# A change to a kernel

A Trainium2 kernel in raw Bass. Each change is traced through the code before it is run; then its result is given, and at the end why.

## The inputs

From the reference program:

~~~python
kernel_name = 'mk_adj_resnorm_d2_adj_512_10e2f9'
_drawn_inputs = setup_inputs
def setup_inputs(seed: int = 0):
    np.random.seed(seed)
    _w = jnp.asarray
    def _rec_inputs():
        import jax
        import jax.numpy as jnp
        _gk = jax.random.key(seed)
        x = -0.0005207 + 1.001 * jax.random.normal(jax.random.fold_in(_gk, 1), (16, 1024, 512), jnp.float32)
        _w = (1.0 + jnp.arange(1024, dtype=jnp.float32)) ** -0.5
        _w = _w / _w.mean()
        _pij = jnp.clip(0.015625 * _w[:, None] * _w[None, :], 0.0, 1.0)
        _a = jax.random.uniform(jax.random.fold_in(_gk, 2), (16, 1024, 1024)) < _pij
        _a = jnp.logical_or(_a, jnp.eye(1024, dtype=bool))
        _af = _a.astype(jnp.float32)
        adj = _af
        return x, adj
    x, adj = _rec_inputs()
    def _L0_gnn_setup():
        import jax, jax.numpy as jnp
        import numpy as np
        N = 4096
        F_IN = 512
        UNITS = 64
        HEADS = 8
        NEG_BIG = -10000000000.0
        key = jax.random.key(seed)
        ks = jax.random.split(key, 7)
        X = jax.random.normal(ks[0], (1, N, F_IN), dtype=jnp.float32)
        A = (jax.random.uniform(ks[1], (1, N, N)) < 0.008).astype(jnp.float32)
        A = jnp.maximum(A, jnp.eye(N, dtype=jnp.float32)[None])
        glorot = lambda k, shp: jax.random.uniform(k, shp, jnp.float32, -1.0, 1.0) * jnp.sqrt(6.0 / (shp[-2] + shp[-1]))
        W = glorot(ks[2], (HEADS, F_IN, UNITS))
        b = jnp.zeros((HEADS, UNITS), dtype=jnp.float32)
        a_self = glorot(ks[3], (HEADS, UNITS, 1))[..., 0]
        a_neigh = glorot(ks[4], (HEADS, UNITS, 1))[..., 0]
        return {'X': X, 'A': A, 'W': W, 'b': b, 'a_self': a_self, 'a_neigh': a_neigh}
    _L0_gnn_all = _L0_gnn_setup()
    _L0_gnn_in = {k: v for k, v in _L0_gnn_all.items() if k in ('W', 'b', 'a_self', 'a_neigh', )}
    del _L0_gnn_all
    def _L1_gnn_setup():
        import jax, jax.numpy as jnp
        import numpy as np
        EPS = 1e-06
        key = jax.random.key(seed)
        k1, k2, k3 = jax.random.split(key, 3)
        B, N, F, O = (8, 4096, 512, 512)
        x = jax.random.normal(k1, (B, N, F), dtype=jnp.float32)
        adj = jax.random.uniform(k2, (B, N, N), dtype=jnp.float32)
        W = jax.random.normal(k3, (O, 2 * F), dtype=jnp.float32) * (1.0 / np.sqrt(2 * F))
        return {'x': x, 'adj': adj, 'W': W}
    _L1_gnn_all = _L1_gnn_setup()
    _L1_gnn_in = {k: v for k, v in _L1_gnn_all.items() if k in ('W', )}
    del _L1_gnn_all
    return {
        "x": x,
        "adj": adj,
        "L0_gnn_W": _L0_gnn_in["W"],
        "L0_gnn_b": _L0_gnn_in["b"],
        "L0_gnn_a_self": _L0_gnn_in["a_self"],
        "L0_gnn_a_neigh": _L0_gnn_in["a_neigh"],
        "L1_gnn_W": _L1_gnn_in["W"],
    }
def setup_inputs(seed=0):
    import zlib
    import numpy as np
    out = dict(_drawn_inputs(seed))
    spreads = {'L0_gnn_b': (0.0, 0.1)}
    factors = {}
    for name, (base, spread) in spreads.items():
        noise = np.random.default_rng([zlib.crc32(name.encode()), seed]).standard_normal(out[name].shape)
        drawn = base * np.exp(spread * noise) if base else spread * noise
        out[name] = jnp.asarray(drawn.astype(out[name].dtype))
    for name, factor in factors.items():
        out[name] = (out[name] * factor).astype(out[name].dtype)
    return out
~~~

## The kernel

This version passes the check below. Parts that the changes do not touch are left out, as marked.

~~~python
from contextlib import ExitStack
import concourse.bass as bass
from concourse import mybir
F32 = mybir.dt.float32
F32R = mybir.dt.float32r
BF16 = mybir.dt.bfloat16
F16 = mybir.dt.float16
F8 = mybir.dt.float8e4
U16 = mybir.dt.uint16
ALU = mybir.AluOpType
ACT = mybir.ActivationFunctionType
AX = mybir.AxisListType
P = 128
LN_EPS = 1e-5
DEG_EPS = 1e-6
# ... lines 16 to 21 left out
EDGE = 0x00C0
UPPER_UNIT = 2.0 ** -9
LOWER_UNIT = -2.0
class Signal:
    def __init__(self, sem, per_batch):
        self.sem, self.per_batch = sem, per_batch
    def at(self, batch, count):
        assert 0 < count <= self.per_batch
        return batch * self.per_batch + count
def gat_sage_kernel(nc, x, adj, gat_w, gat_b, gat_self, gat_neigh, sage_w, out):
    B, N, D = x.shape
    H, _, U = gat_w.shape
    T = N // P
    KC = D // P
    HALF = T // 2
    U1 = U + 1
    HU = H * U
    SC = 2 * H
    BANK = 512
    TPB = BANK // P
    QPB = 3
    GROUPS = (T + QPB - 1) // QPB
# ... lines 44 to 54 stand in the diff
    FIRST, SECOND = slice(0, HALF), slice(HALF, T)
    CHAIN = 4 + 4 * T
    with ExitStack() as ctx:
        def sb(name, shape, dt):
            return ctx.enter_context(nc.sbuf_tensor(name, shape, dt))
# ... lines 60 to 66 stand in the diff
        w0l = sb("w0l", [P, KC, HU], F32R)
        wah_wide = sb("wah_wide", [P, (KC - 1) * SC + P], F32R)
        wal_wide = sb("wal_wide", [P, (KC - 1) * SC + P], F32R)
        wah, wal = (w[:, 0:KC * SC].rearrange("p (c n) -> p c n", c=KC) for w in (wah_wide, wal_wide))
        w1h = sb("w1h", [P, 2 * KC, D], F32R)
        w1l = sb("w1l", [P, 2 * KC, D], F32R)
        xs = sb("xs", [P, T, D], F32)
        x1_parts = sb("x1_parts", [P, 2, T, D], F16)
# ... lines 75 to 80 left out
        packed = [parts_at(0), parts_at(2 * T * D - PARTS * PART)]
        val = [[words[:, i, :, :, 0:U1] for i in range(PARTS)] for words in packed]
        val32 = sb("val32", [P, 2, 2, T, U1], F32)
        upper_halves = val32[:].rearrange("p s k t u -> p (s k t u)").bitcast(BF16).rearrange(
            "p (s k t u z) -> p s k t u z", s=2, k=2, t=T, z=2)[:, :, :, :, :, 1]
        lower = sb("lower", [P, T, U1], F32)
# ... lines 87 to 96 stand in the diff
            return words.bitcast(F8).rearrange("p (n k) -> p k n", k=2)[:, 1]
        sc_row = sb("sc_row", [SC, N], F32)
        s_bc = sb("s_bc", [P, 2, N], F32)
        x1t_h = sb("x1t_h", [P, KC, P], F32R)
        x1t_l = sb("x1t_l", [P, KC, P], F32R)
        step = sb("step", [P, STEP_SLOTS, N], U16)
        tail_x = step[:, :, :].rearrange("p s n -> p (s n)").bitcast(F32).rearrange("p (t d) -> p t d", t=HALF)
        mask = sb("mask", [P, MASK_SLOTS, N], U16)
        sc_nat = sb("sc_nat", [P, T, SC], F32)
        nmax16 = sb("nmax16", [SC, 2], F32)
        diag_first = sb("diag_first", [SC, SC], F32)
        diag16 = sb("diag16", [SC, SC], F32)
        nmax = sb("nmax", [P, SC], F32)
# ... lines 110 to 123 left out
        sd1 = sb("sd1", [P, 2], F32)
        rs1 = sb("rs1", [P, 2], F32)
        degc = sb("degc", [P, T], F32)
        warm = sb("warm", [P, 1], F32)
        deg_sum = sb("deg_sum", [P, T], F32)
        eps = sb("eps", [P, 2], F32)
# ... lines 130 to 140 stand in the diff
            "p (c n) -> p c n", c=KC)
        a_bc = z
        prod = y_out
        wa32 = sb("wa32", [P, KC, SC], F32)
        sage_raw = xs[:, :, :].rearrange("p t d -> p (t d)").rearrange("p (c f) -> p c f", c=KC)
        six = ctx.enter_context(nc.psum_tensor("six", [P, 6 * BANK], F32))
        bank = [six[:, k * BANK:(k + 1) * BANK] for k in range(6)]
        pair = ctx.enter_context(nc.psum_tensor("pair", [P, 2 * BANK], F32))
        bank += [pair[:, 0:BANK], pair[:, BANK:2 * BANK]]
        w_in = [sem(f"w_in{k}") for k in range(4)]
        pool_const, consts = sem("pool_const"), sem("consts")
        w_ready, w1_ps, w1_hi, w1_lo, wa_step = (
            sem("w_ready"), sem("w1_ps"), sem("w1_hi"), sem("w1_lo"), sem("wa_step"))
# ... lines 154 to 172 stand in the diff
        sc_f32 = signal("sc_f32", 2)
        nat_ps = signal("nat_ps", 1)
        nat_sb = signal("nat_sb", 1)
        first_max = signal("first_max", 1)
        first_diag = signal("first_diag", 1)
        diag_ok = signal("diag_ok", 1)
# ... lines 179 to 196 left out
        deg_row = signal("deg_row", T)
# ... lines 198 to 208 left out
        agg_ps = signal("agg_ps", 2 * KC)
# ... lines 210 to 218 left out
        res_ok = signal("res_ok", T)
        ln1_mv = signal("ln1_mv", T)
        ln1_sd = signal("ln1_sd", T)
        y_ok = signal("y_ok", T)
        def rows(v):
            return v.rearrange("h u -> (h u)").partition_broadcast(P)
# ... lines 225 to 231 stand in the diff
        block = ctx.enter_context(nc.Block())
        @block.sync
        def _(sp):
            for c in range(KC):
                sp.dma_start(w_raw[:, c, :].rearrange("p (h u) -> p h u", h=H),
                             gat_w[:, col(c), :].rearrange("h p u -> p h u")).then_inc(w_in[0], 16)
            for t in range(HALF):
                sp.dma_start(lead_x[:, t, :], x[0, t * P:(t + 1) * P, :]).then_inc(lead_in[t].sem, 16)
            sp.dma_start(a_bc[:, 0, :], rows(gat_self)).then_inc(w_in[1], 16)
            sp.dma_start(a_bc[:, 1, :], rows(gat_neigh)).then_inc(w_in[1], 16)
            sp.dma_start(bias_bc[:, :], rows(gat_b)).then_inc(w_in[2], 16)
            sp.dma_start(sage_raw, sage_w.rearrange("(c p) f -> p c f", p=P)).then_inc(w_in[3], 16)
            sp.sem_inc(y_stored[0], 16)
            sp.sem_inc(y_stored[1], 16)
            def load_x(b, t):
                sp.dma_start(xs[:, t, :], x[b, t * P:(t + 1) * P, :]).then_inc(x_in[t].sem, 16)
            def load_lead(b, t):
                sp.dma_start(lead_x[:, t, :], x[b, t * P:(t + 1) * P, :]).then_inc(lead_in[t].sem, 16)
# ... lines 250 to 261 stand in the diff
            def store_scores(b, i):
                sp.wait_ge(sc_f32.sem, sc_f32.at(b, i + 1))
                half = slice(i * HALF * P, (i + 1) * HALF * P)
                sp.dma_start(s_dram[:, half], sc_row[0:H, half]).then_inc(s_stored.sem, 16)
            def load_scores(b, h):
                if h >= 2:
                    sp.wait_ge(stepped.sem, stepped.at(b, (h - 1) * T))
                sp.dma_start(s_bc[:, h % 2], s_dram[h].partition_broadcast(P)).then_inc(s_in[h % 2].sem, 16)
            def first_scores(b):
                store_scores(b, 1)
# ... lines 272 to 282 stand in the diff
            for s in range(2):
# ... lines 284 to 303 stand in the diff
                        s = h - 3
                        sp.wait_ge(xt_ps.sem, xt_ps.at(b + 1, 2 * s + 2))
                        stand(sp)
                        load_adj(b + 1, s)
                sp.wait_ge(masked.sem, masked.at(b, H * T))
                stand(sp)
                for t in range(HALF, T):
# ... lines 311 to 327 stand in the diff
                load_scores(B - 1, h)
            for t in range(T):
                store_y(B - 1, t)
            for s in range(2):
                sp.wait_ge(y_stored[s], 16 * (B * T // 2 + 1))
        @block.gpsimd
        def _(pool):
            pool.memset(ident[:], 0.0).then_inc(pool_const, 1)
            pool.wait_ge(pool_const, 1)
# ... lines 337 to 343 stand in the diff
            pool.memset(wah_wide[:].bitcast(F32), 0.0).then_inc(consts, 1)
            pool.memset(wal_wide[:].bitcast(F32), 0.0).then_inc(consts, 1)
            with pool.Fori(0, B) as b:
                def norm(t):
                    if t >= 2:
                        pool.wait_ge(ln0_sum.sem, ln0_sum.at(b, t - 1))
                    pool.tensor_tensor(z[:, t % 2].rearrange("p (h u) -> p h u", h=H), feat[:, t, :, 0:U],
                                       rden[:, t, :].unsqueeze(2).broadcast_to([P, H, U]),
                                       ALU.mult).then_inc(ln0_norm.sem, 1)
# ... lines 353 to 368 left out
        def _(act):
            def copy(o, i, scale=1.0):
                return act.activation(o, i, ACT.Copy, scale=scale)
            for c in range(2 * KC):
                act.wait_ge(w1_ps, c + 1)
                copy(w1h[:, c, :], bank[c % 2][:]).then_inc(w1_hi, 1)
            def x_high(b, t):
# ... lines 376 to 392 stand in the diff
                    if g >= STEP_SLOTS:
                        act.wait_ge(masked.sem, masked.at(b, g - STEP_SLOTS + 1))
                    if jt == 0:
                        loaded = s_in[h % 2]
                        act.wait_ge(loaded.sem, loaded.at(b, 16 * (h // 2 + 1)))
                        stand(act)
                    act.activation(step[:, g % STEP_SLOTS], s_bc[:, h % 2], ACT.Sigmoid, scale=STEP,
                                   bias=n_step[:, jt, h:h + 1]).then_inc(stepped.sem, 1)
                def weight_exp(o, a, k):
                    act.wait_ge(weights_in.sem, weights_in.at(b, 3))
                    act.activation(o, a[:], ACT.Exp, scale=k).then_inc(weights.sem, 1)
                def pack_first_head(tiles):
                    act.wait_ge(val_rest.sem, val_rest.at(b, 1 if tiles.stop == HALF else 2))
                    for i in range(2):
                        copy(packed[0][:, i, :, tiles, 0:U1],
                             upper_halves[:, i, :, tiles]).then_inc(val_packed.sem, 1)
                def pack_head(h):
                    act.wait_ge(val_rest.sem, val_rest.at(b, h + 2))
                    copy(packed[h % 2][:, 0:2].rearrange("p s k t u -> p (s k t) u")[:, :, 0:U1],
# ... lines 412 to 417 left out
                pack_first_head(FIRST)
                for g in range(H * T):
# ... lines 420 to 426 left out
                    if more and g - 9 in TURN_AT:
                        if g - 9 == TURN_AT[0]:
                            act.wait_ge(ft_ps.sem, ft_ps.at(b, T))
                        x_high(b + 1, TURN_AT.index(g - 9))
                def x1_parts_of(t):
                    act.wait_ge(ln0_nb.sem, ln0_nb.at(b, t + 1))
                    act.activation(x1h[:, t, :], xs[:, t, :], ACT.Identity, bias=nb[:, t:t + 1],
                                   scale=rs[:, t:t + 1]).then_inc(x1_hi.sem, 1)
                    act.wait_ge(x1_hi.sem, x1_hi.at(b, t + 1))
                    act.activation(xs[:, t, :], xs[:, t, :], ACT.Identity, bias=nb[:, t:t + 1],
                                   scale=rs[:, t:t + 1]).then_inc(x1_ok.sem, 1)
                def x1t_high(t):
# ... lines 439 to 441 left out
                    copy(x1t_h[:], bank[5][:].rearrange("p (k n) -> p k n", k=KC)).then_inc(x1t_hi.sem, 1)
                for t in range(T):
                    act.wait_ge(ln0_mv.sem, ln0_mv.at(b, t + 1))
                    act.activation(sd[:, t:t + 1], mv[:, t, 1:2], ACT.Sqrt, bias=eps[:, 0:1],
                                   scale=1.0 / X1_SCALE ** 2).then_inc(ln0_sd.sem, 1)
                    x1_parts_of(t)
                    if more and t == 1:
# ... lines 449 to 451 left out
                def agg_high(half):
                    for f in range(KC):
                        act.wait_ge(agg_ps.sem, agg_ps.at(b, half * KC + f + 1))
                        copy(trh[:, f, :], bank[AGG_BANKS[half][f]][:]).then_inc(aggt_hi.sem, 1)
                def by_degree(t):
# ... lines 457 to 461 left out
                    copy(o2s[:, t % 2], bank[2][:], rdeg[:, t:t + 1]).then_inc(o2_sb.sem, 1)
                def ln1_root(t):
                    act.wait_ge(ln1_mv.sem, ln1_mv.at(b, t + 1))
                    act.activation(sd1[:, t % 2:t % 2 + 1], mv1[:, t % 2, 1:2], ACT.Sqrt,
                                   bias=eps[:, 1:2]).then_inc(ln1_sd.sem, 1)
                agg_high(0)
                x1t_high(1)
                for t in range(T):
                    if more and t >= HALF + 1:
# ... lines 471 to 477 stand in the diff
                    if t == HALF - 1:
                        agg_high(1)
                    if t + 2 < T:
                        x1t_high(t + 2)
                    if t >= 1:
# ... lines 483 to 491 stand in the diff
            score_rows(0, 0)
# ... lines 493 to 500 stand in the diff
        @block.vector
        def _(dve):
            dve.wait_ge(w_in[0], 16 * KC)
            dve.tensor_copy(w0h[:], w_raw).then_inc(w_ready, 1)
            dve.wait_ge(w_ready, 1)
            dve.tensor_tensor(w0l[:], w_raw, w0h[:].bitcast(F32), ALU.subtract).then_inc(w_ready, 1)
            dve.wait_ge(w_in[1], 32)
            dve.wait_ge(consts, N_CONST)
            n = 0
            for c in range(KC):
                for k in range(2):
                    dve.tensor_tensor(prod[:, 0], w_raw[:, c, :], a_bc[:, k, :], ALU.mult).then_inc(wa_step, 1)
# ... lines 513 to 521 left out
            for c in range(2 * KC):
                dve.wait_ge(w1_hi, c + 1)
                dve.tensor_tensor(w1l[:, c, :], bank[c % 2][:], w1h[:, c, :].bitcast(F32),
                                  ALU.subtract).then_inc(w1_lo, 1)
            def value_parts(b, h, tiles=slice(0, T)):
                count = 1 if tiles.stop == HALF else h + 2
                n = tiles.stop - tiles.start
                whole, rest = val32[:, 0, :, tiles], val32[:, 1, :, tiles]
# ... lines 530 to 534 left out
                dve.tensor_tensor(whole, feat[:, tiles, h, :].unsqueeze(1).broadcast_to([P, 2, n, U1]),
                                  key_w[:, :, tiles, h:h + 1].to_broadcast([P, 2, n, U1]),
                                  ALU.mult).then_inc(val_f32.sem, 1)
                dve.wait_ge(val_f32.sem, val_f32.at(b, count))
                dve.tensor_tensor(rest, whole, upper_halves[:, 0, :, tiles], ALU.subtract).then_inc(val_rest.sem, 1)
                dve.wait_ge(val_rest.sem, val_rest.at(b, count))
                dve.tensor_tensor(val[h % 2][2][:, :, tiles], rest, upper_halves[:, 1, :, tiles],
                                  ALU.subtract).then_inc(val_p2.sem, 1)
            def head_sums(b, h, k0, k1):
# ... lines 544 to 553 left out
                dve.tensor_tensor(scaled, sums[:, :, :, 1, :], factor, ALU.mult).then_inc(lower_ok.sem, k1 - k0)
                dve.wait_ge(lower_ok.sem, lower_ok.at(b, h * GROUPS + k1))
                dve.tensor_tensor(split(feat[:, q0:q1, h, :]), sums[:, :, :, 0, :], scaled,
                                  ALU.add).then_inc(head_ok.sem, k1 - k0)
            def ones_column(b):
                dve.memset(feat[:, :, :, U:U1], 1.0).then_inc(ones_ok.sem, 1)
            def x_low(b, t):
                dve.wait_ge(xt_hi.sem, xt_hi.at(b, t + 1))
# ... lines 562 to 572 stand in the diff
                                  bias_bc[:].rearrange("p (h u) -> p h u", h=H), ALU.add).then_inc(ft_sb.sem, 1)
            def first_maximum(b):
                dve.wait_ge(sc_f32.sem, sc_f32.at(b, 1))
                dve.tensor_reduce(nmax16[:, 0:1], sc_row[:, 0:HALF * P], AX.X, ALU.max).then_inc(first_max.sem, 1)
                dve.wait_ge(first_max.sem, first_max.at(b, 1))
                dve.tensor_scalar(diag_first[:], ident[0:SC, 0:SC], nmax16[:, 0:1], None,
                                  ALU.mult).then_inc(first_diag.sem, 1)
            def batch(b, more):
# ... lines 581 to 584 left out
                dve.wait_ge(sc_f32.sem, sc_f32.at(b, 2))
                dve.tensor_reduce(nmax16[:, 1:2], sc_row[:, HALF * P:N], AX.X, ALU.max).then_inc(chain.sem, tick())
                dve.wait_ge(chain.sem, chain.at(b, steps[0]))
                dve.wait_ge(first_diag.sem, first_diag.at(b, 1))
                dve.scalar_tensor_tensor(out=diag16[:], in0=ident[0:SC, 0:SC], scalar=nmax16[:, 1:2], in1=diag_first[:],
                                         op0=ALU.mult, op1=ALU.max).then_inc(diag_ok.sem, 1)
                feature_rows(b, 4)
                dve.wait_ge(nat_ps.sem, nat_ps.at(b, 1))
                dve.tensor_copy(sc_nat[:], bank[2][:, 0:T * SC].rearrange("p (t s) -> p t s", t=T)).then_inc(
# ... lines 594 to 596 left out
                dve.tensor_copy(nmax[:], bank[6][:, 0:SC]).then_inc(chain.sem, tick())
                dve.wait_ge(chain.sem, chain.at(b, steps[0]))
                n_of = nmax[:, H:SC].unsqueeze(1).broadcast_to([P, T, H])
                dve.tensor_tensor(dn[:], sc_nat[:, :, H:SC], n_of, ALU.subtract).then_inc(weights_in.sem, 1)
                dve.tensor_tensor(ts[:], sc_nat[:, :, 0:H], n_of, ALU.add).then_inc(chain.sem, tick())
                dve.tensor_scalar(n_step[:], sc_nat[:, :, H:SC], STEP, None, ALU.mult).then_inc(weights_in.sem, 1)
                dve.wait_ge(chain.sem, chain.at(b, steps[0]))
                dve.tensor_scalar(ts_hi[:], ts[:], 0.0, None, ALU.max).then_inc(weights_in.sem, 1)
                for s in range(2):
                    dve.wait_ge(y_stored[s], b * (16 * T // 2) + 16)
                dve.wait_ge(ft_sb.sem, ft_sb.at(b, HALF))
                dve.wait_ge(weights.sem, weights.at(b, 2))
# ... lines 609 to 615 stand in the diff
                    if g >= MASK_SLOTS:
                        h0, j0 = divmod(g - MASK_SLOTS, T)
                        if j0 == T - 1:
                            dve.wait_ge(sums_ps.sem, sums_ps.at(b, (h0 + 1) * GROUPS))
                        else:
                            dve.wait_ge(mask_used.sem, mask_used.at(b, h0 * (T - 1) + j0 + 1))
                    dve.tensor_tensor(mask[:, g % MASK_SLOTS], adj_t[:, jt, :], step[:, g % STEP_SLOTS],
# ... lines 623 to 634 left out
                dve.tensor_scalar(qry_w[:], qry_exp[:], UPPER_UNIT / LOWER_UNIT, None,
                                  ALU.mult).then_inc(qry_ok.sem, 1)
                for g in range(6, H * T):
                    h, jt = divmod(g, T)
                    mask_word(g)
                    if more and g - 7 in TURN_AT:
                        x_low(b + 1, TURN_AT.index(g - 7))
# ... lines 642 to 650 left out
                def last_head_rows(i, tiles):
                    dve.wait_ge(head_ok.sem, head_ok.at(b, (H - 1) * GROUPS + (1 if i == 0 else GROUPS)))
                    dve.reciprocal(rden[:, tiles, H - 1:H].unsqueeze(3),
                                   feat[:, tiles, H - 1:H, U:U1]).then_inc(rden_ok.sem, 1)
                head_sums(b, H - 1, 0, 1)
                last_head_rows(0, slice(0, QPB))
                dve.wait_ge(chain.sem, chain.at(b, steps[0]))
                dve.wait_ge(rden_ok.sem, rden_ok.at(b, 1))
                dve.tensor_tensor(z[:, 0].rearrange("p (h u) -> p h u", h=H), feat[:, 0, :, 0:U],
                                  rden[:, 0, :].unsqueeze(2).broadcast_to([P, H, U]),
                                  ALU.mult).then_inc(ln0_norm.sem, 1)
# ... lines 662 to 666 left out
                def ln0_stats(t):
# ... lines 668 to 670 left out
                    stand(dve)
                    dve.bn_aggr(mv[:, t, :], stats[:, t % 2]).then_inc(ln0_mv.sem, 1)
                def ln0_factors(t):
# ... lines 674 to 676 left out
                    dve.scalar_tensor_tensor(out=nb[:, t:t + 1], in0=mv[:, t, 0:1], scalar=-1.0, in1=rs[:, t:t + 1],
                                             op0=ALU.mult, op1=ALU.mult).then_inc(ln0_nb.sem, 1)
                def x1t_low(t):
                    dve.wait_ge(x1t_hi.sem, x1t_hi.at(b, t + 1))
                    dve.tensor_tensor(x1t_l[:], bank[5][:].rearrange("p (k n) -> p k n", k=KC),
                                      x1t_h[:].bitcast(F32), ALU.subtract).then_inc(x1t_lo.sem, 1)
                ln0_residual(0)
                for t in range(T):
                    ln0_stats(t)
                    if t + 1 < T:
                        ln0_residual(t + 1)
                    ln0_factors(t)
                    if t < 2:
# ... lines 690 to 696 stand in the diff
                    if t == 1:
                        last_head_rows(1, slice(QPB, T))
                    if more and t == 1:
                        first_maximum(b + 1)
                    if more and 2 <= t < 2 + HALF:
# ... lines 702 to 704 left out
                def ln1(t):
                    s = t % 2
                    if t >= 2:
                        dve.wait_ge(y_ok.sem, y_ok.at(b, t - 1))
                    if more and t == T - 1:
# ... lines 710 to 717 stand in the diff
                        x_low(b + 1, T - 1)
                    dve.wait_ge(o_sum.sem, o_sum.at(b, t + 1))
                    dve.scalar_tensor_tensor(out=z[:, s], in0=z[:, s], scalar=0.0, in1=xs[:, t, :],
                                             op0=ALU.max, op1=ALU.add).then_inc(res_ok.sem, 1)
                    dve.wait_ge(res_ok.sem, res_ok.at(b, t + 1))
                    dve.bn_stats(stats[:, s], z[:, s]).then_inc(chain.sem, tick())
                    dve.wait_ge(chain.sem, chain.at(b, steps[0]))
                    stand(dve)
                    dve.bn_aggr(mv1[:, s], stats[:, s]).then_inc(ln1_mv.sem, 1)
                def ln1_end(t):
# ... lines 728 to 732 left out
                    dve.tensor_scalar(y_out[:, s], z[:, s], mv1[:, s, 0:1], rs1[:, s:s + 1],
                                      ALU.subtract, ALU.mult).then_inc(y_ok.sem, 1)
                def agg_low(half):
                    for f in range(KC):
                        dve.wait_ge(aggt_hi.sem, aggt_hi.at(b, half * KC + f + 1))
                        dve.tensor_tensor(trl[:, f, :], bank[AGG_BANKS[half][f]][:], trh[:, f, :].bitcast(F32),
# ... lines 739 to 741 left out
                for t in range(T):
                    if t == HALF - 1:
                        agg_low(1)
                        x1t_low(t + 2)
                    ln1(t)
                    if t + 2 < T and t != HALF - 1:
# ... lines 748 to 756 stand in the diff
            ones_column(0)
            for t in range(HALF):
                x_low(0, t)
            for t in range(HALF):
                feature_rows(0, t)
# ... lines 762 to 769 stand in the diff
        @block.tensor
        def _(pe):
            def mm(o, l, r, start, stop):
                return pe.matmul(o, l, r, start=start, stop=stop, skip_group_check=True)
            pe.wait_ge(consts, 1)
            pe.wait_ge(w_in[3], 16)
            for f in range(2 * KC):
                if f >= 2:
                    pe.wait_ge(w1_lo, f - 1)
                for c in range(KC):
                    ins = pe.transpose(bank[f % 2][:, col(c)], sage_raw[:, c, f * P:(f + 1) * P], ident[:])
                ins.then_inc(w1_ps, 1)
            pe.wait_ge(w1_lo, 2 * KC)
            pe.wait_ge(w_ready, 4)
            pe.wait_ge(consts, N_CONST)
            def split_product(o, lh, ll, rh, rl, first=True, last=True):
                n = len(lh)
                for k in range(n):
                    for i, (a, c) in enumerate(((lh[k], rh[k]), (lh[k], rl[k]), (ll[k], rh[k]))):
                        ins = mm(o, a, c, first and k == 0 and i == 0, last and k == n - 1 and i == 2)
                return ins
            def turn_x(b, t):
                source, landed = (lead_x[:, t], lead_in[t]) if t < HALF else (tail_x[:, t - HALF], tail_in[t - HALF])
                pe.wait_ge(landed.sem, landed.at(b, 16))
                if t % HALF >= 2:
                    pe.wait_ge(xt_lo.sem, xt_lo.at(b, t - 1))
# ... lines 796 to 809 stand in the diff
                    pe.wait_ge(ft_sb.sem, ft_sb.at(b, t - 1))
                c = t % HALF
# ... lines 812 to 827 stand in the diff
                    ins = pe.transpose(bank[2][:, t * SC:(t + 1) * SC], sc_row[:, col(t)], ident[0:SC, 0:SC])
                ins.then_inc(nat_ps.sem, 1)
                pe.wait_ge(diag_ok.sem, diag_ok.at(b, 1))
                mm(bank[6][:, 0:SC], ones16[:], diag16[:], True, True).then_inc(max_ps.sem, 1)
                features(b, 5)
                def key_tile(h, jt, queries):
                    g = h * T + jt
                    pe.wait_ge(masked.sem, masked.at(b, g + 1))
                    stand(pe)
                    words = mask[:, g % MASK_SLOTS]
                    sides = (high_bytes(words), low_bytes(words))
                    for q in queries:
                        k, i = divmod(q, QPB)
                        for kind in range(2):
                            at = (2 * i + kind) * U1
                            for part in range(PARTS):
                                ins = mm(bank[3 * (h % 2) + k][:, at:at + U1],
                                         sides[kind][:, col(q)],
# ... lines 846 to 848 left out
                        if jt == T - 1 and (i == QPB - 1 or q == T - 1):
                            ins.then_inc(sums_ps.sem, 1)
                    if jt < T - 1 and q == T - 1:
                        ins.then_inc(mask_used.sem, 1)
                features(b, 6)
                features(b, 7)
                for h in range(H):
# ... lines 856 to 859 left out
                    for jt in range(T):
                        if more and h * T + jt in TURN_AT:
                            turn_x(b + 1, TURN_AT.index(h * T + jt))
                        if h == 0 and jt == HALF:
                            pe.wait_ge(val_p2.sem, val_p2.at(b, 2))
                            pe.wait_ge(val_packed.sem, val_packed.at(b, 4))
                            stand(pe)
                        if h < H - 1 or jt < T - EARLY:
                            key_tile(h, jt, range(T))
                        elif jt == T - 1:
                            for queries in (range(0, QPB), range(QPB, T)):
# ... lines 871 to 877 stand in the diff
                    features(b + 1, 2)
                    features(b + 1, 3)
                    pe.wait_ge(sc_f32.sem, sc_f32.at(b + 1, 1))
                    pe.wait_ge(ft_sb.sem, ft_sb.at(b + 1, 2))
                    stand(pe)
                def aggregate(half, f, jt, part):
                    r = (x1h, x1l)[part]
                    ins = mm(bank[AGG_BANKS[half][f]][:], r[:, jt, col(f)],
                             low_bytes(adj_t[:, jt])[:, half * HALF * P:(half + 1) * HALF * P],
                             jt == 0 and part == 0, jt == T - 1 and part == 1)
                    if jt == T - 1 and part == 1:
                        ins.then_inc(agg_ps.sem, 1)
                def turn_x1(t):
                    if t >= 1:
                        pe.wait_ge(x1t_lo.sem, x1t_lo.at(b, t))
                    for k in range(KC):
                        ins = pe.transpose(bank[5][:, col(k)], xs[:, t, col(k)], ident[:])
                    ins.then_inc(x1t_ps.sem, 1)
                def own(t):
# ... lines 897 to 899 left out
                    split_product(bank[O1_BANKS[t % 2]][:], [x1t_h[:, k, :] for k in range(KC)],
                                  [x1t_l[:, k, :] for k in range(KC)], [w1h[:, k, :] for k in range(KC)],
                                  [w1l[:, k, :] for k in range(KC)]).then_inc(o1_ps.sem, 1)
                def neighbours(t):
# ... lines 904 to 907 left out
                    at = col(t % HALF)
                    for k in range(KC):
                        if t == HALF:
                            pe.wait_ge(aggt_lo.sem, aggt_lo.at(b, KC + k + 1))
                        ins = split_product(bank[2][:], [trh[:, k, at]], [trl[:, k, at]], [w1h[:, KC + k, :]],
                                            [w1l[:, KC + k, :]], first=k == 0, last=k == KC - 1)
                    ins.then_inc(o2_ps.sem, 1)
                def aggregate_first(jt, part):
                    part_ok = (x1_hi, x1_lo)[part]
                    pe.wait_ge(part_ok.sem, part_ok.at(b, jt + 1))
                    stand(pe)
# ... lines 919 to 922 left out
                for jt in range(T):
                    aggregate_first(jt, 0)
                    aggregate_first(jt, 1)
                    if jt == 1:
                        if more:
# ... lines 928 to 934 left out
                for t in range(T):
                    if t < 2:
                        pe.wait_ge(aggt_lo.sem, aggt_lo.at(b, t + 1))
                        stand(pe)
                        for jt in range(T):
                            for part in range(2):
                                aggregate(1, 2 + t, jt, part)
                    neighbours(t)
                    if t + 1 < T:
                        own(t + 1)
# ... lines 945 to 971 stand in the diff
_INS = ["x", "adj", "L0_gnn_W", "L0_gnn_b", "L0_gnn_a_self", "L0_gnn_a_neigh", "L1_gnn_W"]
def kernel(**inputs):
    import numpy as _np
    import concourse.bacc as _bacc
    from concourse import mybir as _mybir
# ... lines 977 to 987 left out
~~~

## The check

Each version is built for the chip and then run in the instruction-level simulator with its race detector on. The run must end, and the outputs must be finite and agree with the reference within bounds. A version can fail by a data race, a semaphore race, a deadlock, NaN or inf, wrong values, a read of memory that it has not written, or a refusal by the build. The simulator fills memory that was never written with NaN and refuses most reads of bytes that still belong to an earlier tile.

## Change 1, to the kernel above

~~~diff
--- before.py
+++ after.py
@@ -44,11 +44,9 @@
     AGG_BANKS = ((0, 1, 2, 6), (7, 3, 0, 1))
     O1_BANKS = (4, 6)
     EARLY = 4
-    ADJ_BANKS = (3, 7)
-    ADJ_SLOTS = 3
-    STAGED = 6
-    DEG_ORDER = (0, 1, 2, 6, 7, 3, 4, 5)
-    DEG_AT = {0: (0,), 1: (1,), 2: (2,), 4: (6,), 5: (7,), 6: (3, 4)}
+    WORD_SLOTS = 3
+    SC_BANKS = (6, 7)
+    WORDS_AT = {0: (0,), 1: (1,), 2: (2,), 4: (3, 4), 5: (5,), 6: (6,)}
     XT_BANKS = (6, 7, 6, 7, 0, 1, 0, 1)
     FT_BANKS = (0, 1, 4, 5, 4, 5, 4, 5)
     TURN_AT = (10, 13, 18, 21)
@@ -60,7 +58,6 @@
         def sem(name):
             return ctx.enter_context(nc.semaphore(name))
         ident = sb("ident", [P, P], F32)
-        ident_bf = sb("ident_bf", [P, P], BF16)
         ones16 = sb("ones16", [SC, P], F32)
         bias_bc = sb("bias_bc", [P, HU], F32)
         w0h = sb("w0h", [P, KC, HU], F32R)
@@ -87,10 +84,10 @@
         feat = sb("feat", [P, T, H, U1], F32)
         trh = sb("trh", [P, KC, HALF * P], F32R)
         trl = sb("trl", [P, KC, HALF * P], F32R)
-        adj_nat = sb("adj_nat", [P, ADJ_SLOTS, N], F32)
+        adj_nat = sb("adj_nat", [P, 2, N], F32)
         lead_x = adj_nat[:, 0:2].rearrange("p s (k d) -> p (s k) d", k=2)
         adj_t = sb("adj_t", [P, T, N], U16)
-        row_copy = sb("row_copy", [P, N], BF16)
+        adj_word = sb("adj_word", [P, WORD_SLOTS, N], U16)
         def low_bytes(words):
             return words.bitcast(F8).rearrange("p (n k) -> p k n", k=2)[:, 0]
         def high_bytes(words):
@@ -130,11 +127,9 @@
         nb = sb("nb", [P, T], F32)
         rdeg = sb("rdeg", [P, T], F32)
         mask32 = mask[:, :, :].rearrange("p s n -> p (s n)").bitcast(F32)
-        adj_staged = mask32[:, 4 * D:8 * D].rearrange("p (s n) -> p s n", s=T - STAGED)
+        adj_staged = mask32[:, 4 * D:8 * D].rearrange("p (s n) -> p s n", s=2)
         def adj_rows_at(t):
-            return adj_nat[:, t % ADJ_SLOTS] if t < STAGED else adj_staged[:, t - STAGED]
-        def adj_halves(t):
-            return adj_rows_at(t).bitcast(BF16).rearrange("p (n z) -> p n z", z=2)[:, :, 1]
+            return (adj_nat, adj_staged)[t // 2 % 2][:, t % 2]
         o2s = mask32[:, 0:2 * D].rearrange("p (s d) -> p s d", s=2)
         y_out = mask32[:, 2 * D:4 * D].rearrange("p (s d) -> p s d", s=2)
         w_raw = feat[:, 0:4, :, :].rearrange("p a b c -> p (a b c)")[:, 0:KC * HU].rearrange(
@@ -154,19 +149,14 @@
         x_in = [Signal(sem(f"x_in{t}"), 16) for t in range(T)]
         lead_in = [Signal(sem(f"lead_in{t}"), 16) for t in range(HALF)]
         tail_in = [Signal(sem(f"tail_in{t}"), 16) for t in range(HALF)]
-        a_in = [Signal(sem(f"a_in{s}"), 16 * STAGED // ADJ_SLOTS) for s in range(ADJ_SLOTS)]
-        staged_in = [Signal(sem(f"staged_in{t}"), 16) for t in range(T - STAGED)]
-        def adj_landed(engine, b, t):
-            landed = a_in[t % ADJ_SLOTS] if t < STAGED else staged_in[t - STAGED]
-            engine.wait_ge(landed.sem, landed.at(b, 16 * (t // ADJ_SLOTS + 1) if t < STAGED else 16))
+        a_in = [Signal(sem(f"a_in{s}"), 32) for s in range(4)]
         y_stored = [sem(f"y_stored{s}") for s in range(2)]
         def signal(name, per_batch):
             return Signal(sem(name), per_batch)
         xt_ps = signal("xt_ps", T)
         xt_hi = signal("xt_hi", T)
         xt_lo = signal("xt_lo", T)
-        at_ps = signal("at_ps", T)
-        at_sb = signal("at_sb", T)
+        adj_turned = signal("adj_turned", 16 * T)
         ft_ps = signal("ft_ps", T)
         ft_sb = signal("ft_sb", T)
         sc_ps = signal("sc_ps", 2)
@@ -225,7 +215,7 @@
         s_dram = nc.dram_tensor("self_scores", [H, N], F32, kind="Internal").ap()
         def col(c):
             return slice(c * P, (c + 1) * P)
-        N_CONST = 7
+        N_CONST = 6
         turnstile = sem("turnstile")
         def stand(engine):
             engine.sem_inc(turnstile, 1)
@@ -250,12 +240,12 @@
             def load_tail(b, t):
                 sp.dma_start(tail_x[:, t - HALF, :], x[b, t * P:(t + 1) * P, :]).then_inc(tail_in[t - HALF].sem, 16)
             def load_adj(b, t):
-                landed = a_in[t % ADJ_SLOTS] if t < STAGED else staged_in[t - STAGED]
-                sp.dma_start(adj_rows_at(t), adj[b, t * P:(t + 1) * P, :]).then_inc(landed.sem, 16)
-            def load_late_adj(b, t):
-                sp.wait_ge(at_ps.sem, at_ps.at(b, t - ADJ_SLOTS + 1))
-                sp.wait_ge(deg_row.sem, deg_row.at(b, DEG_ORDER.index(t - ADJ_SLOTS) + 1))
-                load_adj(b, t)
+                if t >= 4:
+                    sp.wait_ge(deg_row.sem, deg_row.at(b, t - 3))
+                sp.dma_start(adj_rows_at(t), adj[b, t * P:(t + 1) * P, :]).then_inc(a_in[t % 4].sem, 16)
+            def turn_adj(b, t):
+                sp.wait_ge(deg_row.sem, deg_row.at(b, t + 1))
+                sp.dma_start_transpose(adj_t[:, :, col(t)], adj_word[:, t % WORD_SLOTS, :]).then_inc(adj_turned.sem, 16)
             def store_y(b, t):
                 sp.wait_ge(y_ok.sem, y_ok.at(b, t + 1))
                 sp.dma_start(out[b, t * P:(t + 1) * P, :], y_out[:, t % 2, :]).then_inc(y_stored[t % 2], 16)
@@ -272,11 +262,10 @@
                 sp.wait_ge(s_stored.sem, s_stored.at(b, 32))
                 load_scores(b, 0)
                 load_scores(b, 1)
-            load_adj(0, 2)
             for t in range(HALF, T):
                 load_tail(0, t)
-            for t in range(STAGED, T):
-                load_adj(0, t)
+            load_adj(0, 2)
+            load_adj(0, 3)
             sp.wait_ge(w1_ps, 2 * KC)
             for t in range(T):
                 load_x(0, t)
@@ -284,20 +273,17 @@
                 sp.wait_ge(xt_ps.sem, xt_ps.at(0, 2 * s + 2))
                 load_adj(0, s)
             store_scores(0, 0)
-            for t in range(3, STAGED):
-                load_late_adj(0, t)
+            for t in range(T):
+                turn_adj(0, t)
+                if t + 4 < T:
+                    load_adj(0, t + 4)
             with sp.Fori(0, B - 1) as b:
                 first_scores(b)
                 for s in range(2):
-                    sp.wait_ge(at_ps.sem, at_ps.at(b, STAGED - 2 + s))
-                    stand(sp)
-                    sp.wait_ge(deg_row.sem, deg_row.at(b, T - 1 + s))
+                    sp.wait_ge(deg_row.sem, deg_row.at(b, 5 + s))
                     stand(sp)
                     load_lead(b + 1, 2 * s)
                     load_lead(b + 1, 2 * s + 1)
-                sp.wait_ge(at_ps.sem, at_ps.at(b, STAGED))
-                stand(sp)
-                load_adj(b + 1, 2)
                 for h in range(2, H):
                     load_scores(b, h)
                     if h in (3, 4):
@@ -311,17 +297,22 @@
                     load_tail(b + 1, t)
                 sp.wait_ge(sums_ps.sem, sums_ps.at(b, H * GROUPS))
                 stand(sp)
-                for t in range(STAGED, T):
+                for t in (2, 3):
                     load_adj(b + 1, t)
                 store_scores(b + 1, 0)
                 for t in range(T):
-                    for late in {4: (3, 4), 5: (5,)}.get(t, ()):
-                        load_late_adj(b + 1, late)
+                    if t == 1:
+                        sp.wait_ge(agg_ps.sem, agg_ps.at(b, 2 * KC))
+                    for turned in {1: (0, 1), 2: (2,), 5: (3, 4), 6: (5,), 7: (6,)}.get(t, ()):
+                        turn_adj(b + 1, turned)
+                    for late in {0: (4,), 1: (5,), 2: (6,), 5: (7,)}.get(t, ()):
+                        load_adj(b + 1, late)
                     sp.wait_ge(res_ok.sem, res_ok.at(b, t + 1))
                     load_x(b + 1, t)
                     if t >= 2:
                         store_y(b, t - 2)
                 store_y(b, T - 2)
+                turn_adj(b + 1, T - 1)
                 store_y(b, T - 1)
             first_scores(B - 1)
             for h in range(2, H):
@@ -337,7 +328,6 @@
             pool.affine_select(out=ident[:], in_=ident[:], compare_op=ALU.not_equal, fill=1.0, base=0,
                                pattern=[[-1, P]], channel_multiplier=1).then_inc(consts, 1)
             pool.wait_ge(consts, 1)
-            pool.tensor_copy(ident_bf[:], ident[:]).then_inc(consts, 1)
             pool.memset(ones16[:], 1.0).then_inc(consts, 1)
             pool.memset(eps[:, 0:1], LN_EPS / X1_SCALE ** 2).then_inc(consts, 1)
             pool.memset(eps[:, 1:2], LN_EPS * X1_SCALE ** 2).then_inc(consts, 1)
@@ -376,17 +366,17 @@
                 act.wait_ge(xt_ps.sem, xt_ps.at(b, t + 1))
                 copy(trh[:, :, col(t % HALF)],
                      bank[XT_BANKS[t]][:].rearrange("p (k n) -> p k n", k=KC)).then_inc(xt_hi.sem, 1)
-            def degrees(b, t):
-                done = DEG_ORDER.index(t)
-                adj_landed(act, b, t)
-                if done:
-                    act.wait_ge(deg_row.sem, deg_row.at(b, done))
-                act.activation(row_copy[:], adj_rows_at(t), ACT.Copy,
+            def adj_words(b, t):
+                landed = a_in[t % 4]
+                act.wait_ge(landed.sem, landed.at(b, 16 * (t // 4 + 1)))
+                if t >= WORD_SLOTS:
+                    act.wait_ge(adj_turned.sem, adj_turned.at(b, 16 * (t - WORD_SLOTS + 1)))
+                act.activation(adj_word[:, t % WORD_SLOTS], adj_rows_at(t), ACT.Copy, scale=float(EDGE),
                                accum_out=deg_sum[:, t:t + 1]).then_inc(deg_row.sem, 1)
             def score_rows(b, i):
                 act.wait_ge(sc_ps.sem, sc_ps.at(b, i + 1))
                 half = slice(i * HALF * P, (i + 1) * HALF * P)
-                copy(sc_row[:, half], bank[6][0:SC, :]).then_inc(sc_f32.sem, 1)
+                copy(sc_row[:, half], bank[SC_BANKS[i]][0:SC, :]).then_inc(sc_f32.sem, 1)
             def batch(b, more):
                 def make_step(g):
                     h, jt = divmod(g, T)
@@ -471,7 +461,7 @@
                         act.wait_ge(o2_ps.sem, o2_ps.at(b, t))
                         x_high(b + 1, t - 1)
                     if more and t == T - 1:
-                        degrees(b + 1, 5)
+                        adj_words(b + 1, 7)
                         act.wait_ge(o2_ps.sem, o2_ps.at(b, T))
                         x_high(b + 1, T - 1)
                     by_degree(t)
@@ -483,9 +473,9 @@
                         ln1_root(t - 1)
                     if more and t == 0:
                         act.wait_ge(rdeg_ok.sem, rdeg_ok.at(b, 1))
-                        act.wait_ge(deg_row.sem, deg_row.at(b, T))
-                    for row in DEG_AT.get(t, ()) if more else ():
-                        degrees(b + 1, row)
+                        act.wait_ge(adj_turned.sem, adj_turned.at(b, 16 * T))
+                    for row in WORDS_AT.get(t, ()) if more else ():
+                        adj_words(b + 1, row)
                 ln1_root(T - 1)
             for t in range(HALF):
                 x_high(0, t)
@@ -493,8 +483,8 @@
             act.wait_ge(ft_ps.sem, ft_ps.at(0, HALF))
             for t in range(HALF, T):
                 x_high(0, t)
-            for t in DEG_ORDER:
-                degrees(0, t)
+            for t in range(T):
+                adj_words(0, t)
             with act.Fori(0, B - 1) as b:
                 batch(b, True)
             batch(B - 1, False)
@@ -562,11 +552,6 @@
                 c = t % HALF
                 dve.tensor_tensor(trl[:, :, col(c)], bank[XT_BANKS[t]][:].rearrange("p (k n) -> p k n", k=KC),
                                   trh[:, :, col(c)].bitcast(F32), ALU.subtract).then_inc(xt_lo.sem, 1)
-            def adj_rows(b, t):
-                dve.wait_ge(at_ps.sem, at_ps.at(b, t + 1))
-                dve.tensor_scalar(adj_t[:, :, col(t)],
-                                  bank[ADJ_BANKS[t % 2]][:].bitcast(BF16).rearrange("p (k n) -> p k n", k=T),
-                                  float(EDGE), None, ALU.mult).then_inc(at_sb.sem, 1)
             def feature_rows(b, t):
                 dve.wait_ge(ft_ps.sem, ft_ps.at(b, t + 1))
                 dve.tensor_tensor(feat[:, t, :, 0:U], bank[FT_BANKS[t]][:].rearrange("p (h u) -> p h u", h=H),
@@ -609,7 +594,7 @@
                 dve.wait_ge(ones_ok.sem, ones_ok.at(b, 1))
                 value_parts(b, 0, FIRST)
                 feature_rows(b, 5)
-                dve.wait_ge(at_sb.sem, at_sb.at(b, T))
+                dve.wait_ge(adj_turned.sem, adj_turned.at(b, 16 * T))
                 def mask_word(g):
                     h, jt = divmod(g, T)
                     dve.wait_ge(stepped.sem, stepped.at(b, g + 1))
@@ -690,7 +675,7 @@
                         head_sums(b, H - 1, 1 + t, 2 + t)
                     if t == 0:
                         dve.wait_ge(deg_row.sem, deg_row.at(b, T))
-                        dve.tensor_scalar(degc[:], deg_sum[:], DEG_EPS, LOWER_UNIT, ALU.max,
+                        dve.tensor_scalar(degc[:], deg_sum[:], EDGE * DEG_EPS, LOWER_UNIT / EDGE, ALU.max,
                                           ALU.mult).then_inc(deg_max.sem, 1)
                         dve.wait_ge(deg_max.sem, deg_max.at(b, 1))
                         dve.reciprocal(rdeg[:], degc[:]).then_inc(rdeg_ok.sem, 1)
@@ -710,8 +695,6 @@
                         ones_column(b + 1)
                     if more and t >= HALF + 1:
                         x_low(b + 1, t - 1)
-                        adj_rows(b + 1, 2 * (t - HALF - 1))
-                        adj_rows(b + 1, 2 * (t - HALF - 1) + 1)
                     dve.wait_ge(o2_sb.sem, o2_sb.at(b, t + 1))
                     dve.tensor_tensor(z[:, s], bank[O1_BANKS[s]][:], o2s[:, s], ALU.add).then_inc(o_sum.sem, 1)
                     if more and t == T - 1:
@@ -748,9 +731,6 @@
                         x1t_low(t + 2)
                     if t >= 1:
                         ln1_end(t - 1)
-                if more:
-                    adj_rows(b + 1, 6)
-                    adj_rows(b + 1, 7)
                 ln1_end(T - 1)
                 assert steps[0] == chain.per_batch, steps
             dve.wait_ge(w_in[2], 16)
@@ -762,8 +742,6 @@
             first_maximum(0)
             for t in range(HALF, T):
                 x_low(0, t)
-            for t in range(T):
-                adj_rows(0, t)
             with dve.Fori(0, B - 1) as b:
                 batch(b, True)
             batch(B - 1, False)
@@ -796,14 +774,6 @@
                 for k in range(KC):
                     ins = pe.transpose(bank[XT_BANKS[t]][:, col(k)], source[:, col(k)], ident[:])
                 ins.then_inc(xt_ps.sem, 1)
-            def turn_adj(b, t):
-                adj_landed(pe, b, t)
-                if t >= 2:
-                    pe.wait_ge(at_sb.sem, at_sb.at(b, t - 1))
-                for jt in range(T):
-                    ins = pe.transpose(bank[ADJ_BANKS[t % 2]][:].bitcast(BF16)[:, col(jt)],
-                                       adj_halves(t)[:, col(jt)], ident_bf[:])
-                ins.then_inc(at_ps.sem, 1)
             def features(b, t):
                 pe.wait_ge(xt_lo.sem, xt_lo.at(b, t + 1))
                 if t >= 4:
@@ -812,16 +782,20 @@
                 split_product(bank[FT_BANKS[t]][:], [trh[:, k, col(c)] for k in range(KC)],
                               [trl[:, k, col(c)] for k in range(KC)], [w0h[:, k, :] for k in range(KC)],
                               [w0l[:, k, :] for k in range(KC)]).then_inc(ft_ps.sem, 1)
-            def scores(b, i):
-                pe.wait_ge(xt_lo.sem, xt_lo.at(b, (i + 1) * HALF))
-                split_product(bank[6][:], [wah_wide[:, k * SC:k * SC + P] for k in range(KC)],
-                              [wal_wide[:, k * SC:k * SC + P] for k in range(KC)],
-                              [trh[:, k, :] for k in range(KC)],
-                              [trl[:, k, :] for k in range(KC)]).then_inc(sc_ps.sem, 1)
+            def scores(b, i, tiles):
+                pe.wait_ge(xt_lo.sem, xt_lo.at(b, i * HALF + tiles.stop))
+                at = slice(tiles.start * P, tiles.stop * P)
+                ins = split_product(bank[SC_BANKS[i]][:, at], [wah_wide[:, k * SC:k * SC + P] for k in range(KC)],
+                                    [wal_wide[:, k * SC:k * SC + P] for k in range(KC)],
+                                    [trh[:, k, at] for k in range(KC)],
+                                    [trl[:, k, at] for k in range(KC)])
+                if tiles.stop == HALF:
+                    ins.then_inc(sc_ps.sem, 1)
+            def second_half(b):
+                scores(b, 1, slice(0, HALF - 1))
+                scores(b, 1, slice(HALF - 1, HALF))
+                features(b, 4)
             def batch(b, more):
-                pe.wait_ge(sc_f32.sem, sc_f32.at(b, 1))
-                scores(b, 1)
-                features(b, 4)
                 pe.wait_ge(sc_f32.sem, sc_f32.at(b, 2))
                 stand(pe)
                 for t in range(T):
@@ -871,7 +845,7 @@
                                 for late_jt in range(T - EARLY, T):
                                     key_tile(h, late_jt, queries)
                 if more:
-                    scores(b + 1, 0)
+                    scores(b + 1, 0, FIRST)
                     features(b + 1, 0)
                     features(b + 1, 1)
                     pe.wait_ge(head_ok.sem, head_ok.at(b, H * GROUPS))
@@ -945,27 +919,22 @@
                     if t + 2 < T:
                         turn_x1(t + 2)
                     if more and HALF <= t < T - 1:
-                        turn_adj(b + 1, 2 * (t - HALF))
-                        turn_adj(b + 1, 2 * (t - HALF) + 1)
-                    if more and HALF <= t < T - 1:
                         turn_x(b + 1, t)
                     if more and t == T - 2:
                         turn_x(b + 1, T - 1)
                 if more:
-                    turn_adj(b + 1, 6)
-                    turn_adj(b + 1, 7)
+                    second_half(b + 1)
                     pe.wait_ge(o2_sb.sem, o2_sb.at(b, T))
                     pe.wait_ge(o_sum.sem, o_sum.at(b, T))
             for t in range(HALF):
                 turn_x(0, t)
-            scores(0, 0)
+            scores(0, 0, FIRST)
             for t in range(HALF):
                 features(0, t)
             pe.wait_ge(ft_sb.sem, ft_sb.at(0, 2))
             for t in range(HALF, T):
                 turn_x(0, t)
-            for t in range(T):
-                turn_adj(0, t)
+            second_half(0)
             with pe.Fori(0, B - 1) as b:
                 batch(b, True)
             batch(B - 1, False)
~~~

### Trace

1. The hunks, in order.
 - Constants: ADJ_BANKS, ADJ_SLOTS, STAGED and DEG_ORDER go. WORD_SLOTS=3, SC_BANKS=(6,7) and WORDS_AT arrive.
 - Buffers: ident_bf and row_copy go. adj_nat shrinks from 3 to 2 slots. adj_word [P,3,N] U16 arrives. adj_rows_at alternates adj_nat and adj_staged.
 - Semaphores: a_in becomes four of 32 per batch. at_ps, at_sb and staged_in go. One adj_turned (16*T per batch) arrives. N_CONST becomes 6.
 - SP: load_adj is gated by deg_row; turn_adj is a DMA transpose from adj_word into adj_t; schedules move.
 - ACT: adj_words replaces degrees; score rows come from bank 6 or 7.
 - DVE: adj_rows goes; mask words wait on adj_turned; the degree scale is divided by EDGE.
 - PE: turn_adj goes; scores takes a tile range; second_half moves to the end of the previous batch.

2. Values. `scale=float(EDGE)` makes each edge 192 = 0x00C0 in U16, as the removed DVE multiply did. accum_out holds 192*deg. `EDGE * DEG_EPS, LOWER_UNIT / EDGE` gives max(192*deg, 192e-6) * (-2/192) = -2*max(deg, 1e-6). The degree is unchanged.

3. Constants and space. Exactly one Pool increment (`pool.tensor_copy(ident_bf...`) is removed and N_CONST drops by one. Per partition, adj_nat loses 4096 bytes, row_copy 2048 and ident_bf 256; adj_word adds 6144. The net is -256 bytes, so space closes.

4. Input slots. t=0,1 and 4,5 use adj_nat 0,1; t=2,3 and 6,7 use adj_staged 0,1. load_adj(b,4) waits deg_row 1 and load_adj(b,7) waits deg_row 4, so each earlier row has been read. a_in[t%4] counts 16 and then 32, and the second load is issued only after the first was consumed through deg_row. load_lead(b+1) waits deg_row 5 and 6, the reads of tiles 4 and 5. adj_staged is mask slots 4 to 7; `load_adj(b + 1, t)` for 2,3 follows `sums_ps.at(b, H * GROUPS)`, and mask words follow adj_turned 16*T, which implies all eight conversions. These reuses are ordered.

5. Does the moved second_half overwrite bank 4 or 7 too early? For b+1, scores(b+1,1) waits xt_lo 7 and then 8. x_low(b+1,7) stands on DVE after o_sum for t=7, so o_sum for t=6, the last reader of bank 4, is done: `res_ok` for t=6 already waited on it. features(b+1,4) also waits ft_sb 3, covering FT tile 2 in bank 4. Bank 7 held AGG_BANKS[1][0], and `pe.wait_ge(aggt_lo.sem, aggt_lo.at(b, KC + k + 1))` at t==HALF covers its readers. In batch 0, bank 7 last held x tile 3, read by x_low(0,3), which xt_lo 7 covers.

6. Split score products. The first writes bank 7 columns 0:384, the second 384:512. The second start clears the has_written bits of the bank, but by the Trainium skill's PSUM page it clears bits and not data, and the first group is complete. Both ranges get all K chunks. sc_ps is raised only at tiles.stop==HALF; matmuls complete in program order, so the count covers both.

7. Is there a cycle in the new SP order? At t=0 SP waits deg_row 1, from ACT's WORDS_AT[0]. At t=1 it waits agg_ps 8, which PE reaches in its own t=1, then deg_row 1,2. At t=2 it needs deg_row 3 from ACT t=2. Turns 3,4 at SP t=5 need deg_row 4,5 from ACT t=4, which needs adj_turned 16 and 32: turns 0,1, issued at SP t=1. ACT t=5 needs turn 2 (SP t=2), ACT t=6 needs turn 3 (SP t=5), word 7 needs turn 4 (SP t=5) and load 7 (SP t=5). Turn 5 is at SP t=6, turn 6 at SP t=7, turn 7 after them. Each producer stands earlier; no cycle appears in the printed lines.

8. adj_t reuse. Turn 0 of b+1 waits agg_ps 2*KC of b, so PE's last reads of adj_t are over; DVE's mask reads precede the last sums. The transposes are all issued by SP, hence one stream, as the DMA page of the Trainium skill demands. Element size is 2 bytes, 128 partitions, destination SBUF.

9. adj_word reuse. ACT's word t writes slot t%3. Word 3 rewrites slot 0, the source of turn 0, behind `act.wait_ge(adj_turned.sem, adj_turned.at(b, 16 * (t - WORD_SLOTS + 1)))`, which is 16. Who may increment by then? turn_adj waits only `deg_row.at(b, t + 1)` before issue and never for an earlier turn. In the prologue turn 0 issues at deg_row 1, turn 1 at 2, turn 2 at 3; ACT makes words 0, 1, 2 without any adj_turned wait. All three transposes can be in flight, each adding 16 to the one semaphore.

10. Can 16 therefore mean something other than turn 0 complete? The Trainium skill's DMA page says that each engine posts its own +1, that completion is not FIFO per issuing engine, and that a wait of 16*(k+1) on a semaphore shared by two in-flight DMAs can pass on the later DMA's increments. Here ten from turn 0 and six from turn 1 satisfy the wait, and word 3 overwrites slot 0 under turn 0. A middle trip: word 5 waits 48 with turns 2,3,4 possibly outstanding. The last: word 7 waits 80 with turns 4,5,6. In the loop turns 0,1 are issued as a pair at SP t=1, so the overlap recurs.

11. Do other lines separate the turns? load_adj between them in the prologue waits deg_row, not adj_turned. The other intermediate DMA waits printed use a semaphore per slot (a_in, lead_in, tail_in, s_in); s_stored is shared but waited on only at its full 32. adj_turned's full-count waits (16*T) are likewise sound; the intermediate ones are not.

12. Weighing. Values, banks, input slots and queue order close. The partial-count waits on adj_turned can be met by different DMAs' increments, from word 3 of batch 0 on, with a write to slot 0 behind that wait as its consequence. The remaining doubt is whether the checker orders transposes from one queue. The likeliest first report is a semaphore race.

Verdict before the run: it fails with a semaphore race (chance of passing: 36 in 100).

### Result

The version failed with a semaphore race.

~~~text
SemaphoreRace: Activation (I-545) waits for semaphore $136 adj_turned >= 16, which can be met by SP (I-88) (incremented it to 16) and also by SP (I-92) (incremented it to 32): on hardware the wait may pass after either.
~~~

## Trying a fix

Steps 9 and 10 found this: I-88 and I-92, which lift `adj_turned` to 16 and 32, are turns 0 and 1, and I-545 is the wait before word 3. Later partial waits share the slip. One semaphore per `adj_word` slot separates those turns without serialising them.

~~~diff
--- before.py
+++ after.py
@@ -157,5 +157,5 @@
         xt_hi = signal("xt_hi", T)
         xt_lo = signal("xt_lo", T)
-        adj_turned = signal("adj_turned", 16 * T)
+        adj_turned = [signal(f"adj_turned{s}", 16 * len(range(s, T, WORD_SLOTS))) for s in range(WORD_SLOTS)]
         ft_ps = signal("ft_ps", T)
         ft_sb = signal("ft_sb", T)
@@ -246,5 +246,6 @@
             def turn_adj(b, t):
                 sp.wait_ge(deg_row.sem, deg_row.at(b, t + 1))
-                sp.dma_start_transpose(adj_t[:, :, col(t)], adj_word[:, t % WORD_SLOTS, :]).then_inc(adj_turned.sem, 16)
+                sp.dma_start_transpose(adj_t[:, :, col(t)], adj_word[:, t % WORD_SLOTS, :]).then_inc(
+                    adj_turned[t % WORD_SLOTS].sem, 16)
             def store_y(b, t):
                 sp.wait_ge(y_ok.sem, y_ok.at(b, t + 1))
@@ -371,5 +372,6 @@
                 act.wait_ge(landed.sem, landed.at(b, 16 * (t // 4 + 1)))
                 if t >= WORD_SLOTS:
-                    act.wait_ge(adj_turned.sem, adj_turned.at(b, 16 * (t - WORD_SLOTS + 1)))
+                    turned = adj_turned[t % WORD_SLOTS]
+                    act.wait_ge(turned.sem, turned.at(b, 16 * (t // WORD_SLOTS)))
                 act.activation(adj_word[:, t % WORD_SLOTS], adj_rows_at(t), ACT.Copy, scale=float(EDGE),
                                accum_out=deg_sum[:, t:t + 1]).then_inc(deg_row.sem, 1)
@@ -474,5 +476,6 @@
                     if more and t == 0:
                         act.wait_ge(rdeg_ok.sem, rdeg_ok.at(b, 1))
-                        act.wait_ge(adj_turned.sem, adj_turned.at(b, 16 * T))
+                        for turned in adj_turned:
+                            act.wait_ge(turned.sem, turned.at(b, turned.per_batch))
                     for row in WORDS_AT.get(t, ()) if more else ():
                         adj_words(b + 1, row)
@@ -595,5 +598,6 @@
                 value_parts(b, 0, FIRST)
                 feature_rows(b, 5)
-                dve.wait_ge(adj_turned.sem, adj_turned.at(b, 16 * T))
+                for turned in adj_turned:
+                    dve.wait_ge(turned.sem, turned.at(b, turned.per_batch))
                 def mask_word(g):
                     h, jt = divmod(g, T)
~~~

Per batch the slots count 48, 48 and 32. Turn t+3 waits for word t+3, which waits for turn t on the same semaphore, so each slot has one transpose in flight. Across batches the full waits on all three semaphores keep the order. The two added semaphores only replace ones that the change freed, and no new dependency arises. The main risk is a second fault in the moved scores or `adj_t` reuse that the first race hid. Chance of passing: 76 in 100.

The patched version passed the check.

The run confirms that the patched version passes the check; it was not run on a chip. The patch cures the fault: a turn can issue only after ACT has waited for the earlier turn in its slot. Turns in different slots may still overlap, and no part of the change is given up. The five hunks were tested only together. The printed lines show no other place to mend.

## Why change 1 failed

The rule is the one that step 10 cites: completion is not FIFO per issuing engine, so an intermediate count on a semaphore that two in-flight DMAs share names neither. Before the change `at_ps` was raised by PE alone and `at_sb` by DVE alone, each in program order, so every intermediate count named one tile.

On a chip ACT could then overwrite slot 0 while turn 0 still reads it, giving wrong adjacency; not run.

The trace in hindsight. The forecast was right. Steps 9 and 10 decided it. The result settles step 12's doubt whether transposes from one queue count as ordered: the checker objects to the pair. Step 7's search for a cycle covers only the printed lines, but the patched version ran to its end with the same SP schedule.

To carry over. When DMAs replace work that an in-order engine did, check each wait on a shared semaphore: if an increment that the wait does not count is ordered neither after the wait nor after the increments that it counts, the wait does not name the earlier DMAs. A semaphore per reused slot, with one DMA in flight on each, mends this; so does issuing the later DMA only after a wait for the earlier one's full count.
